# A change to a kernel

A Trainium2 kernel in raw Bass. Each change is traced through the code before it is run; then its result is given, and at the end why.

## The inputs

From the reference program:

~~~python
kernel_name = 'mk_seq_postln_d2_jaxref_r8_4bf7a7'
~~~

The reference program's inputs, by name, type and shape:

~~~text
L0_attn_x: float32 [4, 512, 128]
L0_attn_wq: float32 [1024, 128]
L0_attn_w_kv_down: float32 [64, 128]
L0_attn_w_k_up: float32 [1024, 64]
L0_attn_w_v_up: float32 [1024, 64]
L0_attn_wo: float32 [128, 1024]
L0_ffn_keys: float32 [16, 128]
L0_ffn_w1: float32 [16, 512, 128]
L0_ffn_b1: float32 [16, 512]
L0_ffn_w2: float32 [16, 128, 512]
L0_ffn_b2: float32 [16, 128]
L0_ffn_rw: float32 [16, 128]
L0_ffn_rb: float32 [16]
L1_attn_Wq: float32 [128, 128]
L1_attn_Wk: float32 [128, 128]
L1_attn_Wv: float32 [128, 128]
L1_ffn_wqkv: float32 [2, 128, 1536]
L1_ffn_q_scale: float32 [2, 64]
L1_ffn_k_scale: float32 [2, 64]
L1_ffn_wo: float32 [2, 512, 128]
L1_ffn_ln_g: float32 [2, 128]
L1_ffn_ln_b: float32 [2, 128]
L1_ffn_w1: float32 [2, 128, 682]
L1_ffn_b1: float32 [2, 682]
L1_ffn_w2: float32 [2, 341, 128]
L1_ffn_b2: float32 [2, 128]
~~~

## The kernel

This version passes the check below. Parts that the changes do not touch are left out, as marked.

~~~python
# ... lines 1 to 3 stand in the diff
from concourse import mybir
ALU = mybir.AluOpType
ACT = mybir.ActivationFunctionType
AX = mybir.AxisListType
F32 = mybir.dt.float32
BF16 = mybir.dt.bfloat16
F32R = mybir.dt.float32r
P = 128
NB = 4
S = 512
D = 128
TPB = S // P
NT = NB * TPB
EPS = 1e-5
# ... lines 18 to 24 left out
FB = FF // P
# ... lines 26 to 28 left out
QUADS = NH1 // 4
LAYERS = 2
NH2 = 8
HD2 = 64
# ... lines 33 to 35 left out
HID = 341
HB = 3
HROWS = [P, P, HID - 2 * P]
class Preloaded:
    def __init__(self, nc, ctx, io):
        self.loads = []
        def tile(name, shape, dt=F32):
            return ctx.enter_context(nc.sbuf_tensor("pre_" + name, shape, dt))
        def load(dst, src):
            self.loads.append((dst, src))
        self.w1 = tile("w1", [P, 2, FF + FB])
# ... lines 47 to 64 left out
        self.wqkv = [tile(f"wqkv{i}", [P, 3, INNER]) for i in range(LAYERS)]
        self.wo = [tile(f"wo{i}", [P, INNER // P, D]) for i in range(LAYERS)]
        self.base_c = tile("base_c", [P, TPB, 2, HD2])
        self.base_s = tile("base_s", [P, TPB, 2, HD2])
        self.qks = [tile(f"qks{i}", [P, 2, HD2]) for i in range(LAYERS)]
# ... lines 70 to 88 left out
def shift_halves(nc, keep, src, b, done):
    full = keep["xT_full"]
    nc.scalar.activation(full[0:64, b, 0:S], src[0:64, :], ACT.Copy)
    nc.scalar.activation(full[64:P, b, 1:S + 1], src[64:P, :], ACT.Copy).then_inc(done, 1)
class Norm:
    def __init__(self, nc, ctx, keep, ps, banks, ready, counts, prefix, shifted=False):
        def sb(name, shape):
            return ctx.enter_context(nc.sbuf_tensor(prefix + name, shape, F32))
        def sem(name):
            return nc.alloc_semaphore(prefix + name)
        self.nc, self.keep, self.ps, self.banks, self.ready, self.counts = nc, keep, ps, banks, ready, counts
        self.shifted = shifted
# ... lines 101 to 104 left out
        self.eps = sb("eps", [P, TPB])
        self.neg_half = sb("neg_half", [P, TPB])
# ... lines 107 to 111 left out
        self.norm_done = sem("norm_done")
        self.turn_mm = sem("turn_mm")
        self.turn_ev = sem("turn_ev")
    def pool(self, pool):
        nc = self.nc
        nc.gpsimd.memset(self.eps[:, :], EPS).then_inc(self.consts, 1)
        nc.gpsimd.memset(self.neg_half[:, :], -0.5).then_inc(self.consts, 1)
# ... lines 119 to 127 left out
    def vector(self, dve):
        nc, x = self.nc, self.keep["x"]
        def moments(b):
# ... lines 131 to 137 left out
        def normalise(b):
# ... lines 139 to 166 left out
def attention0(nc, ctx, io, keep):
    def sb(name, shape, dt=F32):
        return ctx.enter_context(nc.sbuf_tensor("a_" + name, shape, dt))
    def sem(name):
        return nc.alloc_semaphore("a_" + name)
    ps = keep["ps"]
    qk_ps = ps[:, 0, :]
    o_ps = ps[:, 6, :]
    m_ps = ps[:, 7, :]
# ... lines 176 to 195 left out
    prob = sb("prob", [P, 4, S])
# ... lines 197 to 199 left out
    ones = sb("ones", [P, P])
    x, xT, ident = keep["x"], keep["xT"], keep["ident"]
# ... lines 202 to 214 left out
    qkT_ev = sem("qkT_ev")
    s_mm = sem("s_mm")
    max_done = sem("max_done")
    exp_done = sem("exp_done")
    pT_mm = sem("pT_mm")
    pT_ev = [sem(f"pT_ev{j}") for j in range(2)]
    o_mm = sem("o_mm")
    o_ev = sem("o_ev")
# ... lines 223 to 226 left out
    y_mm = sem("y_mm")
    y_add = sem("y_add")
# ... lines 229 to 232 left out
    block = ctx.enter_context(nc.Block())
# ... lines 234 to 272 left out
        def rope_sum(n, w):
            pool.wait_ge(rope_mul, 2 * n + w + 1)
            wait_past(pool, qkT_mm, 2 * n + w - 1)
            nc.gpsimd.tensor_tensor(qk_r[:, w, :, :], qk_c[:, w, :, :], qk_s[:, w, :, :], ALU.add
                                    ).then_inc(rope_add, 1)
# ... lines 278 to 314 left out
        def copy_pT(n, p):
            act.wait_ge(pT_mm, NU * n + 2 * p + 2)
            nc.scalar.activation(probT[:, 1, 0:width(p)], ps[:, 5, 0:width(p)], ACT.Copy).then_inc(pT_ev[1], 1)
        def copy_o(n):
            act.wait_ge(o_mm, n + 1)
            wait_past(act, o_norm, n)
            nc.scalar.activation(o_sb[:, :], o_ps, ACT.Copy).then_inc(o_ev, 1)
# ... lines 322 to 366 left out
        def rowmax(n, b, p, j):
            u = 2 * p + j
            dve.wait_ge(s_mm, NU * n + u + 1)
            nc.vector.tensor_reduce(negmax[:, u:u + 1], score_ps(b, p, j)[:, 0:width(p)], AX.X, ALU.max,
                                    negate=True).then_inc(max_done, 1)
        def copy_pT(n, p):
            dve.wait_ge(pT_mm, NU * n + 2 * p + 1)
            nc.vector.tensor_copy(probT[:, 0, 0:width(p)], ps[:, 4, 0:width(p)]).then_inc(pT_ev[0], 1)
        def reciprocal(n, b):
            dve.wait_ge(exp_done, NU * (n + 1))
            wait_past(dve, r_wide, n)
            nc.vector.reciprocal(rden[:, :], den[:, b % 2, :]).then_inc(recip, 1)
        def normalise(n):
            dve.wait_ge(r_mm, n + 1)
            dve.wait_ge(o_ev, n + 1)
            wait_past(dve, y_mm, n)
            nc.vector.tensor_tensor(oT[:, :], m_ps, o_sb[:, :], ALU.mult).then_inc(o_norm, 1)
# ... lines 384 to 488 left out
        def spread(n):
            pe.wait_ge(r_wide, n + 1)
            wait_past(pe, y_add, n)
            for t in range(TPB):
                ins = nc.tensor.transpose(m_ps[:, t * P:(t + 1) * P], rden_x[:, t * P:(t + 1) * P], ident[:, :])
            ins.then_inc(r_mm, 1)
# ... lines 495 to 550 left out
    def sb(name, shape, dt=F32):
        return ctx.enter_context(nc.sbuf_tensor("m_" + name, shape, dt))
    def sem(name):
        return nc.alloc_semaphore("m_" + name)
    ps = keep["ps"]
    pre = keep["pre"]
    w1, w2, b2, iota = pre.w1, pre.w2, pre.b2, pre.iota
# ... lines 558 to 570 left out
    eps = sb("eps", [P, TPB])
    neg_half = sb("neg_half", [P, TPB])
    neg_one = sb("neg_one", [P, TPB])
    ones = sb("ones", [P, P])
# ... lines 575 to 591 left out
    hid = sb("hid", [P, 2, FB, S])
    hidp = sb("hidp", [P, 2, 2, FB, S], F32R)
    x, xT, ident = keep["x"], keep["xT"], keep["ident"]
# ... lines 595 to 604 left out
    norm_done = sem("norm_done")
# ... lines 606 to 630 left out
    gelu_done = sem("gelu_done")
# ... lines 632 to 638 left out
    block = ctx.enter_context(nc.Block())
# ... lines 640 to 654 left out
        def spread(e, k):
            sp.dma_start(gate_all[:, k, :], gates_d[bass.ds(e, 1), :].broadcast_to([P, NB * S])).then_inc(g_ld[k], 16)
# ... lines 657 to 994 left out
def attention1(nc, ctx, io, keep):
    def sb(name, shape, dt=F32):
        return ctx.enter_context(nc.sbuf_tensor("c_sb_" + name, shape, dt))
    def sem(name):
        return nc.alloc_semaphore("c_" + name)
    ps = keep["ps"]
    m_ps = ps[:, 7, :]
# ... lines 1002 to 1017 left out
    x, xT, ident = keep["x"], keep["xT"], keep["ident"]
# ... lines 1019 to 1021 left out
    v_mm = sem("v_mm")
    v_ev = sem("v_ev")
# ... lines 1024 to 1032 left out
    exp_done = sem("exp_done")
# ... lines 1034 to 1045 left out
    norm = Norm(nc, ctx, keep, ps, [0, 1, 2, 3], x_add, [QUADS * (b + 1) for b in range(NB)], "cn_", shifted=True)
    block = ctx.enter_context(nc.Block())
# ... lines 1048 to 1056 left out
        last = turn - 3
# ... lines 1058 to 1105 left out
        def copy_v(b):
            act.wait_ge(v_mm, b + 1)
            nc.scalar.activation(v_all[:, b * TPB:(b + 1) * TPB, :].rearrange("p t d -> p (t d)"), o_ps, ACT.Copy
                                 ).then_inc(v_ev, 1)
# ... lines 1110 to 1121 left out
        def copy_o(m):
            act.wait_ge(pv_mm, m + 1)
            if m:
                act.wait_ge(oT_mm, m)
            nc.scalar.activation(oT[:, :], o_ps, ACT.Copy).then_inc(oT_ev, 1)
# ... lines 1127 to 1245 left out
    def _(pe):
# ... lines 1247 to 1256 left out
        def project_v(b):
            if b:
                pe.wait_ge(v_ev, b)
# ... lines 1260 to 1264 left out
            ins.then_inc(v_mm, 1)
# ... lines 1266 to 1300 left out
        def sums(m, t):
            if t == 0:
# ... lines 1303 to 1305 left out
                pe.wait_ge(exp_done, NUNIT * (m + 1))
# ... lines 1307 to 1358 left out
                    sums(m - 1, r // 2)
        turn_o(NQ - 2)
        for t in range(TPB):
# ... lines 1362 to 1382 stand in the diff
    qk_raw = sb("qk_raw", [P, 2, INNER])
    sqr = sb("sqr", [P, 2 * INNER])
    ssq = sb("ssq", [P, 2 * NH2])
    ssqc = sb("ssqc", [P, 2 * NH2])
    rn = sb("rn", [P, TPB, 2 * NH2])
    neg_half = sb("neg_half", [P, 2 * NH2])
# ... lines 1389 to 1399 left out
    prob = sb("prob", [P, 2, 2, 2 * P])
    probT = sb("probT", [P, 2, 2, 2 * P])
    rden_x = sb("rden_x", [P, NH2, HD2])
    ones = sb("ones", [P, HD2])
    o_sb = sb("o_sb", [P, INNER])
    oT = sb("oT", [P, INNER])
    x, xs, ident = keep["x"], keep["xT_full"], keep["ident"]
    inited = sem("inited")
    tab_done = sem("tab_done")
    qk_mm = sem("qk_mm")
    v_mm = sem("v_mm")
    v_ev = sem("v_ev")
# ... lines 1412 to 1421 left out
    qkT_ev = sem("qkT_ev")
# ... lines 1423 to 1425 left out
    exp_done = sem("exp_done")
    pT_mm = sem("pT_mm")
    pT_ev = [sem(f"pT_ev{k}") for k in range(2)]
    o_mm = sem("o_mm")
    recip = sem("recip")
    o_ev = sem("o_ev")
    r_wide = sem("r_wide")
    r_mm = sem("r_mm")
# ... lines 1434 to 1454 stand in the diff
                ins = nc.gpsimd.tensor_tensor(
                    qk_s[:, :, :].rearrange("p w (g d) -> p w g d", d=HD2)[:, :, :, a:a + h],
                    raw[:, :, :, h - a:2 * h - a], tab(tab_s, t, a, a + h), ALU.mult)
            ins.then_inc(rope_mul, 1)
        def norms(n, t):
# ... lines 1460 to 1472 left out
        def widen(n):
            pool.wait_ge(recip, n + 1)
# ... lines 1475 to 1494 stand in the diff
            wait_past(act, c_mul, n)
            wait_past(act, sqr_done, n)
            nc.scalar.activation(qk_raw[:, :, :], ps[:, 0:2, :], ACT.Copy).then_inc(raw_done, 1)
        def squares(n):
            act.wait_ge(raw_done, n + 1)
            wait_past(act, ssq_sum, n)
            nc.scalar.activation(sqr[:, :], qk_raw[:, :, :].rearrange("p a n -> p (a n)"), ACT.Square
# ... lines 1502 to 1508 stand in the diff
                                 ).then_inc(qkT_ev, 1)
        def copy_kT(n, t):
            act.wait_ge(qkT_mm, 2 * n + 2)
            k4 = ps[:, 1, :].rearrange("p (a n) -> p a n", n=P)
            nc.scalar.activation(kT[:, t % 2, :, WIN:KEYS], k4, ACT.Copy).then_inc(qkT_ev, 1)
            nc.scalar.activation(kT[:, (t + 1) % 2, :, 0:WIN], k4[:, :, P - WIN:P], ACT.Copy).then_inc(qkT_ev, 1)
        def exps(n, t, k):
# ... lines 1516 to 1521 stand in the diff
                u = head(k, i)
                ins = nc.scalar.activation(prob[:, k % 2, i, WIN + c.start:2 * P],
                                           ps[:, 2 + k % 2, i * KEYS + c.start:(i + 1) * KEYS], ACT.Exp,
                                           bias=negmax[:, u:u + 1], scale=rn[:, t, u:u + 1], accum_out=den[:, t % 2, u:u + 1])
            ins.then_inc(exp_done, 1)
        def copy_pT(n, t, k):
            act.wait_ge(pT_mm, PAIRS * n + k + 1)
            c = slice(0 if t else P, 2 * P)
            nc.scalar.activation(probT[:, 1, :, c], ps[:, 5, :].rearrange("p (i c) -> p i c", i=2)[:, :, c],
                                 ACT.Copy).then_inc(pT_ev[1], 1)
        def copy_o(n):
# ... lines 1533 to 1547 stand in the diff
                copy_o(n - 1)
            copy_pT(n, t, 1)
            if n + 2 < NT:
                copy_qk(n + 2)
# ... lines 1552 to 1555 left out
            copy_pT(n, t, 3)
            if n + 1 < NT:
                copy_kT(n + 1, (t + 1) % TPB)
            if n + 2 < NT:
# ... lines 1560 to 1581 stand in the diff
                                    tab(tab_c, t, 0, HD2), ALU.mult).then_inc(c_mul, 1)
        def rope_sum(n):
            dve.wait_ge(rope_mul, n + 1)
            dve.wait_ge(c_mul, n + 1)
            wait_past(dve, qkT_mm, 2 * n)
            nc.vector.tensor_tensor(qk_r[:, :, :], qk_c[:, :, :], qk_s[:, :, :], ALU.add).then_inc(rope_add, 1)
        def squares(n):
# ... lines 1589 to 1594 left out
        def rowmax(n, t, k):
# ... lines 1596 to 1602 left out
            nc.vector.tensor_tensor(negmax[:, us], negraw[:, us], rn[:, t, us], ALU.mult).then_inc(max_done, 1)
        def copy_pT(n, t, k):
            dve.wait_ge(pT_mm, PAIRS * n + k + 1)
            c = slice(0 if t else P, 2 * P)
            nc.vector.tensor_copy(probT[:, 0, :, c], ps[:, 4, :].rearrange("p (i c) -> p i c", i=2)[:, :, c]
                                  ).then_inc(pT_ev[0], 1)
        def reciprocal(n, t):
            dve.wait_ge(exp_done, PAIRS * (n + 1))
            wait_past(dve, r_wide, n)
            nc.vector.reciprocal(rden[:, :], den[:, t % 2, :]).then_inc(recip, 1)
        def normalise(n):
            dve.wait_ge(r_mm, n + 1)
            dve.wait_ge(o_ev, n + 1)
            wait_past(dve, y_mm, n)
            nc.vector.tensor_tensor(oT[:, :], m_ps, o_sb[:, :], ALU.mult).then_inc(o_norm, 1)
# ... lines 1618 to 1628 stand in the diff
                squares(n + 1)
            copy_pT(n, t, 0)
            if n + 1 < NT:
                rope_sum(n + 1)
            rowmax(n, t, 2)
            rowmax(n, t, 3)
            if n:
                normalise(n - 1)
            copy_pT(n, t, 2)
            reciprocal(n, t)
            if n + 2 < NT:
# ... lines 1640 to 1663 stand in the diff
            src = k_n if w else qk_r[:, 0, :]
            for a in range(4):
                ins = nc.tensor.transpose(ps[:, w, a * P:(a + 1) * P], src[:, a * P:(a + 1) * P], ident[:, :])
            ins.then_inc(qkT_mm, 1)
        def scores(n, t, m):
# ... lines 1669 to 1674 stand in the diff
                                 wmask[:, 1 if t else 0, c][:, None, :].broadcast_to([P, 2, KEYS - c.start]),
                                 start=True, stop=False, skip_group_check=True)
# ... lines 1677 to 1685 left out
        def turn_p(n, t, k):
            pe.wait_ge(exp_done, PAIRS * n + k + 1)
            wait_past(pe, pT_ev[k % 2], 2 * n + k // 2)
# ... lines 1689 to 1693 left out
        def values(n, t, m):
            for j in range(2):
                pe.wait_ge(pT_ev[j], 2 * n + m + 1)
            if m == 0:
                wait_past(pe, o_ev, n)
                pe.wait_ge(v_ev, n + 1)
# ... lines 1700 to 1709 left out
        def spread(n):
            pe.wait_ge(r_wide, n + 1)
            pe.wait_ge(v_ev, min(n + 3, NT))
            wait_past(pe, y_add, n)
# ... lines 1714 to 1717 left out
        def output(n):
            pe.wait_ge(o_norm, n + 1)
            for a in range(4):
# ... lines 1721 to 1733 stand in the diff
            if n + 2 < NT:
                project_qk(n + 2, (t + 2) % TPB)
            turn_p(n, t, 0)
            turn_p(n, t, 1)
# ... lines 1738 to 1744 left out
            if n + 1 < NT:
                turn_qk(n + 1, 1)
            turn_p(n, t, 3)
            if n:
# ... lines 1749 to 1762 stand in the diff
    pre = keep["pre"]
    w1, w2, b1, lgb = pre.m_w1[layer], pre.m_w2[layer], pre.m_b1[layer], pre.m_lgb[layer]
    hT = sb("hT", [P, S])
# ... lines 1766 to 1769 left out
    eps = sb("eps", [P, TPB])
    neg_half = sb("neg_half", [P, TPB])
    hn = sb("hn", [P, TPB, D])
# ... lines 1773 to 1779 stand in the diff
    h_mm = sem("h_mm")
    stats_done = sem("stats_done")
# ... lines 1782 to 1784 left out
    hn_done = sem("hn_done")
    hn_mm = sem("hn_mm")
    hn_ev = sem("hn_ev")
    g_mm = sem("g_mm")
    a_mm = sem("a_mm")
    gelu_done = sem("gelu_done")
    hid_done = sem("hid_done")
    y_mm = sem("y_mm")
# ... lines 1793 to 1815 stand in the diff
            nc.scalar.activation(hT[64:P, 1:S], ps[64:P, 0, 0:S - 1], ACT.Copy).then_inc(x1_ev, 1)
        def copy_hn(b):
            act.wait_ge(hn_mm, b + 1)
            nc.scalar.activation(hnT[:, b % 2, :], ps[:, 2, :], ACT.Identity, scale=lgb[:, 0:1], bias=lgb[:, 1:2]
                                 ).then_inc(hn_ev, 1)
# ... lines 1821 to 1848 stand in the diff
                nc.vector.bn_stats(stats[:, b * TPB + t, :], ps[:, 1, t * P:(t + 1) * P]).then_inc(stats_done, 1)
            dve.wait_ge(stats_done, TPB * (b + 1))
# ... lines 1851 to 1853 left out
        def normalise(b):
# ... lines 1855 to 1857 left out
            for t in range(TPB):
                n = b * TPB + t
# ... lines 1860 to 1898 stand in the diff
        def turn_hn(b):
# ... lines 1900 to 1980 stand in the diff
            return ctx.enter_context(nc.sbuf_tensor("keep_" + name, shape, F32))
        def run(phase, *args):
            with nc.cleanup_on_exit(), ExitStack() as inner:
                phase(nc, inner, *args)
        ps = ctx.enter_context(nc.psum_tensor("ps", [P, 8, 512], F32))
        xT_full = tile("xT", [P, NB, S + 1])
        keep = dict(ps=ps, x=tile("x", [P, NT, D]), ident=tile("ident", [P, P]),
                    xT_full=xT_full, xT=xT_full[:, :, 1:S + 1], pre=Preloaded(nc, ctx, io))
        for phase in (attention0, experts0, attention1):
# ... lines 1990 to 1999 stand in the diff
    angle = np.arange(length, dtype=f32)[:, None] * inv[None, :].astype(f32)
    angle = np.concatenate([angle, angle], 1)
# ... lines 2002 to 2031 left out
def layouts(i):
# ... lines 2033 to 2057 left out
    b1 = np.zeros((LAYERS, 2, HB * P), np.float32)
# ... lines 2059 to 2063 left out
def kernel(**inputs):
# ... lines 2065 to 2070 left out
    io = {name: nc.dram_tensor(name, a.shape, mybir.dt.from_np(a.dtype), kind="ExternalInput").ap()
# ... lines 2072 to 2076 left out
~~~

## The check

Each version is built for the chip and then run in the instruction-level simulator with its race detector on. The run must end, and the outputs must be finite and agree with the reference within bounds. A version can fail by a data race, a semaphore race, a deadlock, NaN or inf, wrong values, a read of memory that it has not written, or a refusal by the build. The simulator fills memory that was never written with NaN and refuses most reads of bytes that still belong to an earlier tile.

## Change 1, to the kernel above

~~~diff
--- before.py
+++ after.py
@@ -1,3 +1,4 @@
+from collections import namedtuple
 from contextlib import ExitStack
 import numpy as np
 import concourse.bass as bass
@@ -1362,21 +1363,38 @@
             sums(NQ - 1, t)
         turn_o(NQ - 1)
         norm.tensor(pe)
-def local_attention(nc, ctx, io, keep, layer):
+class Tiles:
+    def __init__(self, nc, ctx):
+        self.nc, self.ctx, self.known = nc, ctx, {}
+    def tile(self, name, shape):
+        if name not in self.known:
+            self.known[name] = self.ctx.enter_context(self.nc.sbuf_tensor(name, shape, F32))
+        return self.known[name]
+Local = namedtuple("Local", "tables gpsimd scalar vector tensor qkT_ev exp_done pT_ev o_ev y_add")
+LocalPool = namedtuple("LocalPool", "clear start step")
+LocalScalar = namedtuple("LocalScalar", "start step last copy_qk squares copy_v copy_qT copy_kT")
+LocalVector = namedtuple("LocalVector", "clear start step last rope_c squares rope_sum")
+LocalTensor = namedtuple("LocalTensor", "start step last project_qk project_v turn_qk")
+Mlp = namedtuple("Mlp", "gpsimd scalar vector tensor x1_ev hn_ev hn_done gelu_done hid_done x2_ev f_norm_done")
+MlpPool = namedtuple("MlpPool", "clear deviation add_x3 final_deviation")
+MlpScalar = namedtuple("MlpScalar", "shift copy_hn batch last")
+MlpVector = namedtuple("MlpVector", "moments normalise batch last")
+MlpTensor = namedtuple("MlpTensor", "turn_x turn_h turn_hn up batch last")
+def local_attention(nc, keep, tiles, layer):
     def head(k, i):
         return 4 * (k // 2) + 2 * i + k % 2
     def keys(t):
         return slice(0 if t else WIN, KEYS)
-    def sb(name, shape, dt=F32):
-        return ctx.enter_context(nc.sbuf_tensor(f"l{layer}_sb_" + name, shape, dt))
+    def sb(name, shape):
+        return tiles.tile("l_sb_" + name, shape)
     def sem(name):
         return nc.alloc_semaphore(f"l{layer}_" + name)
     ps = keep["ps"]
     o_ps = ps[:, 6, :]
     m_ps = ps[:, 7, :]
     PAIRS = NH2 // 2
-    tab_c = sb("tab_c", [P, TPB, 2, HD2])
-    tab_s = sb("tab_s", [P, TPB, 2, HD2])
+    tab_c = sb(f"tab_c{layer}", [P, TPB, 2, HD2])
+    tab_s = sb(f"tab_s{layer}", [P, TPB, 2, HD2])
     pre = keep["pre"]
     wqkv, wo, qks = pre.wqkv[layer], pre.wo[layer], pre.qks[layer]
     base_c, base_s, wmask, identb = pre.base_c, pre.base_s, pre.wmask, pre.identb
@@ -1434,21 +1452,29 @@
     o_norm = sem("o_norm")
     y_mm = sem("y_mm")
     y_add = sem("y_add")
-    block = ctx.enter_context(nc.Block())
     def tab(tile, t, a, b):
         return tile[:, t, :, a:b][:, :, None, :].broadcast_to([P, 2, NH2, b - a])
-    def each_tile(eng, step):
-        for n in range(NT):
-            step(n, n % TPB)
-    @block.gpsimd
-    def _(pool):
-        nc.gpsimd.memset(neg_half[:, :], -0.5).then_inc(inited, 1)
-        nc.gpsimd.memset(prob[:, :, :, :], 0.0).then_inc(inited, 1)
-        nc.gpsimd.memset(ones[:, :], 1.0).then_inc(inited, 1)
-        pool.wait_ge(inited, 4)
+    def v_ps(n):
+        return m_ps if n else ps[:, 2, :]
+    def tables(eng):
+        h = HD2 // 2
+        eng.tensor_tensor(tab_c[:, :, :, :], base_c[:, :, :, :],
+                          qks[:, None, :, :].broadcast_to([P, TPB, 2, HD2]), ALU.mult).then_inc(tab_done, 1)
+        for a in (0, h):
+            eng.tensor_tensor(tab_s[:, :, :, a:a + h], base_s[:, :, :, a:a + h],
+                              qks[:, None, :, h - a:2 * h - a].broadcast_to([P, TPB, 2, h]), ALU.mult
+                              ).then_inc(tab_done, 1)
+    def gpsimd(pool):
+        def clear():
+            nc.gpsimd.memset(neg_half[:, :], -0.5).then_inc(inited, 1)
+            nc.gpsimd.memset(prob[:, :, :, :], 0.0).then_inc(inited, 1)
+            nc.gpsimd.memset(ones[:, :], 1.0).then_inc(inited, 1)
+            pool.wait_ge(inited, 4)
         h = HD2 // 2
         raw = qk_raw[:, :, :].rearrange("p w (g d) -> p w g d", d=HD2)
         def rope_s(n, t):
+            if n == 0:
+                pool.wait_ge(tab_done, 3)
             pool.wait_ge(raw_done, n + 1)
             wait_past(pool, rope_add, n)
             for a in (0, h):
@@ -1475,20 +1501,18 @@
             wait_past(pool, r_mm, n)
             nc.gpsimd.tensor_tensor(rden_x[:, :, :], rden[:, :, None].broadcast_to([P, NH2, HD2]),
                                     ones[:, None, :].broadcast_to([P, NH2, HD2]), ALU.mult).then_inc(r_wide, 1)
-        pool.wait_ge(tab_done, 3)
-        rope_s(0, 0)
-        norms(0, 0)
-        rope_s(1, 1)
-        def step(n, t):
+        def start():
+            rope_s(0, 0)
+            norms(0, 0)
+            rope_s(1, 1)
+        def step(n):
             if n + 1 < NT:
-                norms(n + 1, (t + 1) % TPB)
+                norms(n + 1, (n + 1) % TPB)
             widen(n)
             if n + 2 < NT:
-                rope_s(n + 2, (t + 2) % TPB)
-        each_tile(pool, step)
-    @block.scalar
-    def _(act):
-        act.wait_ge(inited, 4)
+                rope_s(n + 2, (n + 2) % TPB)
+        return LocalPool(clear, start, step)
+    def scalar(act):
         def copy_qk(n):
             act.wait_ge(qk_mm, n + 1)
             wait_past(act, rope_mul, n)
@@ -1502,7 +1526,7 @@
                                  ).then_inc(sqr_done, 1)
         def copy_v(n, t):
             act.wait_ge(v_mm, n + 1)
-            nc.scalar.activation(v[:, t, :], m_ps, ACT.Copy).then_inc(v_ev, 1)
+            nc.scalar.activation(v[:, t, :], v_ps(n), ACT.Copy).then_inc(v_ev, 1)
         def copy_qT(n, t):
             act.wait_ge(qkT_mm, 2 * n + 1)
             nc.scalar.activation(qT[:, t % 2, :, :], ps[:, 0, :].rearrange("p (a n) -> p a n", n=P), ACT.Copy
@@ -1516,6 +1540,8 @@
             c = keys(t)
             j = PAIRS * n + k
             act.wait_ge(max_done, j + 1)
+            if layer == 0 and n == 0 and k == 0:
+                act.wait_ge(inited, 4)
             if k == 0:
                 wait_past(act, recip, n - 1)
             for i in range(2):
@@ -1533,15 +1559,17 @@
             act.wait_ge(o_mm, n + 1)
             wait_past(act, o_norm, n)
             nc.scalar.activation(o_sb[:, :], o_ps, ACT.Copy).then_inc(o_ev, 1)
-        copy_qk(0)
-        squares(0)
-        copy_v(0, 0)
-        copy_qk(1)
-        copy_qT(0, 0)
-        copy_kT(0, 0)
-        squares(1)
-        copy_v(1, 1)
-        def step(n, t):
+        def start():
+            copy_qk(0)
+            squares(0)
+            copy_v(0, 0)
+            copy_qk(1)
+            copy_qT(0, 0)
+            copy_kT(0, 0)
+            squares(1)
+            copy_v(1, 1)
+        def step(n):
+            t = n % TPB
             exps(n, t, 0)
             exps(n, t, 1)
             if n:
@@ -1560,22 +1588,26 @@
                 squares(n + 2)
             if n + 2 < NT:
                 copy_v(n + 2, (t + 2) % TPB)
-        each_tile(act, step)
-        copy_o(NT - 1)
-    @block.vector
-    def _(dve):
-        nc.vector.memset(xs[64:P, :, 0:1], 0.0).then_inc(inited, 1)
-        dve.wait_ge(inited, 4)
-        h = HD2 // 2
-        nc.vector.tensor_tensor(tab_c[:, :, :, :], base_c[:, :, :, :],
-                                qks[:, None, :, :].broadcast_to([P, TPB, 2, HD2]), ALU.mult).then_inc(tab_done, 1)
-        for a in (0, h):
-            nc.vector.tensor_tensor(tab_s[:, :, :, a:a + h], base_s[:, :, :, a:a + h],
-                                    qks[:, None, :, h - a:2 * h - a].broadcast_to([P, TPB, 2, h]), ALU.mult
-                                    ).then_inc(tab_done, 1)
-        dve.wait_ge(tab_done, 3)
+        def last(mlp):
+            n, t = NT - 1, TPB - 1
+            exps(n, t, 0)
+            exps(n, t, 1)
+            copy_o(n - 1)
+            copy_pT(n, t, 1)
+            mlp.shift(0)
+            exps(n, t, 2)
+            exps(n, t, 3)
+            copy_pT(n, t, 3)
+            copy_o(n)
+            mlp.copy_hn(0)
+        return LocalScalar(start, step, last, copy_qk, squares, copy_v, copy_qT, copy_kT)
+    def vector(dve):
+        def clear():
+            nc.vector.memset(xs[64:P, :, 0:1], 0.0).then_inc(inited, 1)
         raw = qk_raw[:, :, :].rearrange("p w (g d) -> p w g d", d=HD2)
         def rope_c(n, t):
+            if n == 0:
+                dve.wait_ge(tab_done, 3)
             dve.wait_ge(raw_done, n + 1)
             wait_past(dve, rope_add, n)
             nc.vector.tensor_tensor(qk_c[:, :, :].rearrange("p w (g d) -> p w g d", d=HD2), raw,
@@ -1618,11 +1650,13 @@
         def add_y(n):
             dve.wait_ge(y_mm, n + 1)
             nc.vector.tensor_tensor(x[:, n, :], m_ps[:, 0:D], x[:, n, :], ALU.add).then_inc(y_add, 1)
-        rope_c(0, 0)
-        squares(0)
-        rope_sum(0)
-        rope_c(1, 1)
-        def step(n, t):
+        def start():
+            rope_c(0, 0)
+            squares(0)
+            rope_sum(0)
+            rope_c(1, 1)
+        def step(n):
+            t = n % TPB
             rowmax(n, t, 0)
             rowmax(n, t, 1)
             if n + 1 < NT:
@@ -1640,24 +1674,46 @@
                 rope_c(n + 2, (t + 2) % TPB)
             if n:
                 add_y(n - 1)
-        each_tile(dve, step)
-        normalise(NT - 1)
-        add_y(NT - 1)
-    @block.tensor
-    def _(pe):
-        pe.wait_ge(inited, 4)
+        def last(mlp):
+            n, t = NT - 1, TPB - 1
+            rowmax(n, t, 0)
+            rowmax(n, t, 1)
+            copy_pT(n, t, 0)
+            rowmax(n, t, 2)
+            rowmax(n, t, 3)
+            normalise(n - 1)
+            copy_pT(n, t, 2)
+            reciprocal(n, t)
+            mlp.moments(0)
+            add_y(n - 1)
+            mlp.normalise(0)
+            normalise(n)
+            add_y(n)
+        return LocalVector(clear, start, step, last, rope_c, squares, rope_sum)
+    def tensor(pe, ahead):
         def shifted(n, t):
             return xs[:, n // TPB, t * P:(t + 1) * P]
         def project_qk(n, t):
+            if n == 0 and ahead is None:
+                pe.wait_ge(inited, 4)
+            elif n == 0:
+                pe.wait_ge(ahead.x1_ev, 2 * NB)
+                pe.wait_ge(ahead.hn_done, NB)
+            if ahead is not None:
+                pe.wait_ge(ahead.x2_ev, n // TPB + 1)
             wait_past(pe, raw_done, n)
             wait_past(pe, qkT_ev, 3 * (n - 1))
             for w in range(2):
                 ins = nc.tensor.matmul(ps[:, w, :], shifted(n, t), wqkv[:, w, :], start=True, stop=True)
             ins.then_inc(qk_mm, 1)
         def project_v(n, t):
+            if n == 0 and ahead is not None:
+                pe.wait_ge(ahead.hn_ev, NB)
+            if n == 1 and ahead is not None:
+                pe.wait_ge(ahead.x2_ev, NB)
             wait_past(pe, y_add, n - 2)
             wait_past(pe, v_ev, n)
-            nc.tensor.matmul(m_ps, shifted(n, t), wqkv[:, 2, :], start=True, stop=True).then_inc(v_mm, 1)
+            nc.tensor.matmul(v_ps(n), shifted(n, t), wqkv[:, 2, :], start=True, stop=True).then_inc(v_mm, 1)
         def turn_qk(n, w):
             pe.wait_ge(raw_done, min(n + 2, NT))
             pe.wait_ge(qk_norm if w else rope_add, n + 1)
@@ -1669,6 +1725,11 @@
             c = keys(t)
             if m == 0:
                 pe.wait_ge(qkT_ev, 3 * n + 3)
+            if n == 0 and m == 0:
+                pe.wait_ge(v_ev, 1)
+                if ahead is not None:
+                    pe.wait_ge(ahead.gelu_done, HB * NB)
+                    pe.wait_ge(ahead.hid_done, HB * NB)
             wait_past(pe, exp_done, PAIRS * n + 2 * m)
             for j in range(2):
                 nc.tensor.matmul(ps[:, 2 + j, 0:2 * KEYS].rearrange("p (i c) -> p i c", i=2)[:, :, c], identb[:, :],
@@ -1721,13 +1782,15 @@
                 ins = nc.tensor.matmul(m_ps[:, 0:D], oT[:, a * P:(a + 1) * P], wo[:, a, :],
                                        start=(a == 0), stop=(a == 3))
             ins.then_inc(y_mm, 1)
-        project_qk(0, 0)
-        project_v(0, 0)
-        project_qk(1, 1)
-        project_v(1, 1)
-        turn_qk(0, 0)
-        turn_qk(0, 1)
-        def step(n, t):
+        def start():
+            project_qk(0, 0)
+            project_v(0, 0)
+            project_qk(1, 1)
+            project_v(1, 1)
+            turn_qk(0, 0)
+            turn_qk(0, 1)
+        def step(n):
+            t = n % TPB
             scores(n, t, 0)
             if n:
                 values(n - 1, (t - 1) % TPB, 1)
@@ -1749,14 +1812,32 @@
                 output(n - 1)
             if n + 2 < NT:
                 project_v(n + 2, (t + 2) % TPB)
-        each_tile(pe, step)
-        values(NT - 1, TPB - 1, 1)
-        spread(NT - 1)
-        output(NT - 1)
-def gated_mlp(nc, ctx, io, keep, layer):
+        def last(mlp):
+            n, t = NT - 1, TPB - 1
+            scores(n, t, 0)
+            values(n - 1, t - 1, 1)
+            mlp.turn_x(0)
+            turn_p(n, t, 0)
+            turn_p(n, t, 1)
+            scores(n, t, 1)
+            values(n, t, 0)
+            spread(n - 1)
+            mlp.turn_h(0)
+            turn_p(n, t, 2)
+            turn_p(n, t, 3)
+            output(n - 1)
+            values(n, t, 1)
+            spread(n)
+            mlp.turn_x(1)
+            mlp.turn_hn(0)
+            mlp.up(0, 0)
+            output(n)
+        return LocalTensor(start, step, last, project_qk, project_v, turn_qk)
+    return Local(tables, gpsimd, scalar, vector, tensor, qkT_ev, exp_done, pT_ev, o_ev, y_add)
+def gated_mlp(nc, keep, tiles, layer):
     onward = layer + 1 < LAYERS
-    def sb(name, shape, dt=F32):
-        return ctx.enter_context(nc.sbuf_tensor(f"g{layer}_sb_" + name, shape, dt))
+    def sb(name, shape):
+        return tiles.tile("g_sb_" + name, shape)
     def sem(name):
         return nc.alloc_semaphore(f"g{layer}_" + name)
     ps = keep["ps"]
@@ -1773,7 +1854,12 @@
     hnT = sb("hnT", [P, 2, S])
     gl = sb("gl", [P, 2, S])
     hid = sb("hid", [P, 2, HB, S])
-    x, xT, ident = keep["x"], keep["xT"], keep["ident"]
+    x, x3, ident = keep["x"], keep["x3"], keep["ident"]
+    LAST = NB - 1
+    f_stats = sb("f_stats", [P, NT, 6])
+    f_mv = sb("f_mv", [P, NT, 2])
+    f_var = sb("f_var", [P, NT])
+    f_rstd = sb("f_rstd", [P, NT])
     inited = sem("inited")
     x1_mm = sem("x1_mm")
     x1_ev = sem("x1_ev")
@@ -1793,23 +1879,37 @@
     y_add = sem("y_add")
     x2_mm = sem("x2_mm")
     x2_ev = sem("x2_ev")
-    block = ctx.enter_context(nc.Block())
-    @block.gpsimd
-    def _(pool):
-        nc.gpsimd.memset(eps[:, :], EPS).then_inc(inited, 1)
-        nc.gpsimd.memset(neg_half[:, :], -0.5).then_inc(inited, 1)
-        nc.gpsimd.memset(hT[:, 0:1], 0.0).then_inc(inited, 1)
-        nc.gpsimd.memset(hid[:, :, HB - 1, :], 1.0).then_inc(inited, 1)
-        pool.wait_ge(inited, 4)
-        for b in range(NB):
+    x3_add = sem("x3_add")
+    f_stats_done = sem("f_stats_done")
+    f_mv_done = sem("f_mv_done")
+    f_var_done = sem("f_var_done")
+    f_rstd_done = sem("f_rstd_done")
+    f_norm_done = sem("f_norm_done")
+    def gpsimd(pool):
+        def clear():
+            nc.gpsimd.memset(eps[:, :], EPS).then_inc(inited, 1)
+            nc.gpsimd.memset(neg_half[:, :], -0.5).then_inc(inited, 1)
+            nc.gpsimd.memset(hT[:, 0:1], 0.0).then_inc(inited, 1)
+            nc.gpsimd.memset(hid[:, :, HB - 1, :], 1.0).then_inc(inited, 1)
+            pool.wait_ge(inited, 4)
+        def deviation(b):
             t = slice(b * TPB, (b + 1) * TPB)
             pool.wait_ge(mv_done, b + 1)
             nc.gpsimd.tensor_tensor(var[:, t], mv[:, t, 1], eps[:, :], ALU.add).then_inc(var_done, 1)
             pool.wait_ge(var_done, b + 1)
             nc.gpsimd.tensor_tensor(rstd[:, t], var[:, t], neg_half[:, :], ALU.pow).then_inc(rstd_done, 1)
-    @block.scalar
-    def _(act):
-        act.wait_ge(inited, 4)
+        def add_x3(b):
+            ts = slice(b * TPB, (b + 1) * TPB)
+            pool.wait_ge(x1_mm, b + 1)
+            nc.gpsimd.tensor_tensor(x[:, ts, :], x[:, ts, :], x3[:, ts, :], ALU.add).then_inc(x3_add, 1)
+        def final_deviation(b):
+            t = slice(b * TPB, (b + 1) * TPB)
+            pool.wait_ge(f_mv_done, b + 1)
+            nc.gpsimd.tensor_tensor(f_var[:, t], f_mv[:, t, 1], eps[:, :], ALU.add).then_inc(f_var_done, 1)
+            pool.wait_ge(f_var_done, b + 1)
+            nc.gpsimd.tensor_tensor(f_rstd[:, t], f_var[:, t], neg_half[:, :], ALU.pow).then_inc(f_rstd_done, 1)
+        return MlpPool(clear, deviation, add_x3, final_deviation)
+    def scalar(act):
         def shift(b):
             act.wait_ge(x1_mm, b + 1)
             nc.scalar.activation(hT[0:64, :], ps[0:64, 0, :], ACT.Copy).then_inc(x1_ev, 1)
@@ -1821,28 +1921,39 @@
         def copy_x2(b):
             act.wait_ge(x2_mm, b + 1)
             shift_halves(nc, keep, ps[:, 7, :], b, x2_ev)
-        shift(0)
-        copy_hn(0)
-        for b in range(NB):
+        def gelu(b, k):
+            r = HROWS[k]
+            n = b * HB + k
+            act.wait_ge(g_mm, n + 1)
+            if n >= 2:
+                act.wait_ge(hid_done, n - 1)
+            nc.scalar.activation(gl[0:r, n % 2, :], ps[0:r, 3 + n % 2, :], ACT.Gelu, bias=b1[0:r, 1, k:k + 1]
+                                 ).then_inc(gelu_done, 1)
+        def batch(b):
             if b + 1 < NB:
                 shift(b + 1)
             for k in range(HB):
-                r = HROWS[k]
-                n = b * HB + k
-                act.wait_ge(g_mm, n + 1)
-                if n >= 2:
-                    act.wait_ge(hid_done, n - 1)
-                nc.scalar.activation(gl[0:r, n % 2, :], ps[0:r, 3 + n % 2, :], ACT.Gelu, bias=b1[0:r, 1, k:k + 1]
-                                     ).then_inc(gelu_done, 1)
+                gelu(b, k)
             if b + 1 < NB:
                 copy_hn(b + 1)
             if onward and b:
                 copy_x2(b - 1)
-        if onward:
-            copy_x2(NB - 1)
-    @block.vector
-    def _(dve):
-        dve.wait_ge(inited, 4)
+        def last(local):
+            local.copy_qk(0)
+            local.squares(0)
+            gelu(LAST, 0)
+            local.copy_v(0, 0)
+            gelu(LAST, 1)
+            gelu(LAST, 2)
+            copy_x2(LAST - 1)
+            local.copy_qk(1)
+            local.copy_qT(0, 0)
+            copy_x2(LAST)
+            local.copy_kT(0, 0)
+            local.squares(1)
+            local.copy_v(1, 1)
+        return MlpScalar(shift, copy_hn, batch, last)
+    def vector(dve):
         def moments(b):
             dve.wait_ge(h_mm, b + 1)
             for t in range(TPB):
@@ -1860,39 +1971,92 @@
                 ins = nc.vector.tensor_scalar(hn[:, t, :], ps[:, 1, t * P:(t + 1) * P], mv[:, n, 0:1],
                                               rstd[:, n:n + 1], ALU.subtract, ALU.mult)
             ins.then_inc(hn_done, 1)
-        moments(0)
-        normalise(0)
-        for b in range(NB):
-            for k in range(HB):
-                r = HROWS[k]
-                n = b * HB + k
-                if b + 1 < NB and k == 1:
-                    moments(b + 1)
-                if b + 1 < NB and k == 2:
-                    normalise(b + 1)
-                dve.wait_ge(gelu_done, n + 1)
-                dve.wait_ge(a_mm, n + 1)
-                if k == 0 and b >= 2:
-                    dve.wait_ge(y_mm, b - 1)
-                nc.vector.scalar_tensor_tensor(hid[0:r, b % 2, k, :], ps[0:r, 5 + n % 2, :], b1[0:r, 0, k:k + 1],
-                                               gl[0:r, n % 2, :], ALU.add, ALU.mult).then_inc(hid_done, 1)
+        def gate(b, k):
+            r = HROWS[k]
+            n = b * HB + k
+            dve.wait_ge(gelu_done, n + 1)
+            dve.wait_ge(a_mm, n + 1)
+            if n == 0 and layer == 0:
+                dve.wait_ge(inited, 4)
+            if k == 0 and b >= 2:
+                dve.wait_ge(y_mm, b - 1)
+            nc.vector.scalar_tensor_tensor(hid[0:r, b % 2, k, :], ps[0:r, 5 + n % 2, :], b1[0:r, 0, k:k + 1],
+                                           gl[0:r, n % 2, :], ALU.add, ALU.mult).then_inc(hid_done, 1)
+        def add(b):
             dve.wait_ge(y_mm, b + 1)
+            if not onward:
+                dve.wait_ge(x3_add, b + 1)
             ts = slice(b * TPB, (b + 1) * TPB)
             nc.vector.tensor_tensor(x[:, ts, :], ps[:, 7, :].rearrange("p (t d) -> p t d", d=D), x[:, ts, :],
                                     ALU.add).then_inc(y_add, 1)
-    @block.tensor
-    def _(pe):
+        def final_moments(b):
+            for n in range(b * TPB, (b + 1) * TPB):
+                if b == LAST:
+                    dve.wait_ge(y_add, n - LAST * TPB + LAST + 1)
+                else:
+                    dve.wait_ge(y_add, b + 1)
+                nc.vector.bn_stats(f_stats[:, n, :], x[:, n, :]).then_inc(f_stats_done, 1)
+            dve.wait_ge(f_stats_done, TPB * (b + 1))
+            for n in range(b * TPB, (b + 1) * TPB):
+                ins = nc.vector.bn_aggr(f_mv[:, n, :], f_stats[:, n, :])
+            ins.then_inc(f_mv_done, 1)
+        def final_norm(b):
+            dve.wait_ge(f_rstd_done, b + 1)
+            for n in range(b * TPB, (b + 1) * TPB):
+                ins = nc.vector.tensor_scalar(x[:, n, :], x[:, n, :], f_mv[:, n, 0:1], f_rstd[:, n:n + 1],
+                                              ALU.subtract, ALU.mult)
+            ins.then_inc(f_norm_done, 1)
+        def add_tiles():
+            dve.wait_ge(x3_add, NB)
+            for t in range(TPB):
+                n = LAST * TPB + t
+                dve.wait_ge(y_mm, LAST + t + 1)
+                nc.vector.tensor_tensor(x[:, n, :], ps[:, 7, t * P:(t + 1) * P], x[:, n, :], ALU.add
+                                        ).then_inc(y_add, 1)
+        def batch(b):
+            gate(b, 0)
+            if not onward and b:
+                final_moments(b - 1)
+            if b + 1 < NB:
+                moments(b + 1)
+            gate(b, 1)
+            if b + 1 < NB:
+                normalise(b + 1)
+            gate(b, 2)
+            if not onward and b:
+                final_norm(b - 1)
+            if onward or b < LAST:
+                add(b)
+            else:
+                add_tiles()
+                final_moments(b)
+                final_norm(b)
+        def last(local):
+            local.rope_c(0, 0)
+            gate(LAST, 0)
+            local.squares(0)
+            gate(LAST, 1)
+            gate(LAST, 2)
+            local.rope_sum(0)
+            add(LAST)
+            local.rope_c(1, 1)
+        return MlpVector(moments, normalise, batch, last)
+    def tensor(pe, ahead):
         def turn(bank, src, done):
             for t in range(TPB):
                 ins = nc.tensor.transpose(ps[:, bank, t * P:(t + 1) * P], src(t), ident[:, :])
             ins.then_inc(done, 1)
         def turn_x(b):
+            pe.wait_ge(ahead.y_add, TPB * (b + 1))
             if b:
                 pe.wait_ge(x1_ev, 2 * b)
+            else:
+                pe.wait_ge(ahead.qkT_ev, 3 * NT)
             turn(0, lambda t: x[:, b * TPB + t, :], x1_mm)
         def turn_h(b):
             pe.wait_ge(x1_ev, 2 * (b + 1))
-            pe.wait_ge(inited, 3)
+            if layer == 0:
+                pe.wait_ge(inited, 3)
             if b:
                 pe.wait_ge(hn_done, b)
             turn(1, lambda t: hT[:, t * P:(t + 1) * P], h_mm)
@@ -1900,81 +2064,168 @@
             pe.wait_ge(hn_done, b + 1)
             if b:
                 pe.wait_ge(hn_ev, b)
+            else:
+                pe.wait_ge(ahead.exp_done, NH2 // 2 * NT)
             turn(2, lambda t: hn[:, t, :], hn_mm)
-        def up(b):
-            for k in range(HB):
-                if k == 1 and b + 1 < NB:
-                    turn_h(b + 1)
-                r = HROWS[k]
-                n = b * HB + k
-                if k == 0:
-                    pe.wait_ge(hn_ev, b + 1)
-                if n >= 2:
-                    pe.wait_ge(gelu_done, n - 1)
-                nc.tensor.matmul(ps[0:r, 3 + n % 2, :], w1[:, 1, k * P:k * P + r], hnT[:, b % 2, :],
-                                 start=True, stop=True).then_inc(g_mm, 1)
-                if n >= 2:
-                    pe.wait_ge(hid_done, n - 1)
-                nc.tensor.matmul(ps[0:r, 5 + n % 2, :], w1[:, 0, k * P:k * P + r], hnT[:, b % 2, :],
-                                 start=True, stop=True).then_inc(a_mm, 1)
+        def up(b, k):
+            r = HROWS[k]
+            n = b * HB + k
+            if k == 0:
+                pe.wait_ge(hn_ev, b + 1)
+            if n >= 2:
+                pe.wait_ge(gelu_done, n - 1)
+            else:
+                pe.wait_ge(ahead.exp_done, NH2 // 2 * NT)
+                pe.wait_ge(ahead.pT_ev[0], 2 * NT)
+            nc.tensor.matmul(ps[0:r, 3 + n % 2, :], w1[:, 1, k * P:k * P + r], hnT[:, b % 2, :],
+                             start=True, stop=True).then_inc(g_mm, 1)
+            if n >= 2:
+                pe.wait_ge(hid_done, n - 1)
+            else:
+                pe.wait_ge(ahead.pT_ev[1], 2 * NT)
+                pe.wait_ge(ahead.o_ev, NT)
+            nc.tensor.matmul(ps[0:r, 5 + n % 2, :], w1[:, 0, k * P:k * P + r], hnT[:, b % 2, :],
+                             start=True, stop=True).then_inc(a_mm, 1)
         def down(b):
             pe.wait_ge(hid_done, HB * (b + 1))
             if b:
                 pe.wait_ge(y_add, b)
                 if onward:
                     pe.wait_ge(x2_ev, b)
+            else:
+                pe.wait_ge(ahead.y_add, NT)
             for t in range(TPB):
                 for k in range(HB):
                     r = HROWS[k] + (k == HB - 1)
                     ins = nc.tensor.matmul(ps[:, 7, t * P:(t + 1) * P], hid[0:r, b % 2, k, t * P:(t + 1) * P],
                                            w2[0:r, k, :], start=(k == 0), stop=(k == HB - 1))
+                if b == LAST and not onward and t + 1 < TPB:
+                    ins.then_inc(y_mm, 1)
             ins.then_inc(y_mm, 1)
         def turn_x2(b):
             pe.wait_ge(y_add, b + 1)
             turn(7, lambda t: x[:, b * TPB + t, :], x2_mm)
-        turn_x(0)
-        turn_h(0)
-        turn_hn(0)
-        for b in range(NB):
-            if b + 1 < NB:
+        def batch(b):
+            if b and b + 1 < NB:
                 turn_x(b + 1)
-            up(b)
+            for k in range(HB):
+                if k == 1 and b + 1 < NB:
+                    turn_h(b + 1)
+                if b or k:
+                    up(b, k)
             if onward and b:
                 turn_x2(b - 1)
             if b + 1 < NB:
                 turn_hn(b + 1)
             down(b)
-        if onward:
-            turn_x2(NB - 1)
+        def last(local):
+            local.project_qk(0, 0)
+            for k in range(HB):
+                up(LAST, k)
+            local.project_v(0, 0)
+            turn_x2(LAST - 1)
+            local.project_qk(1, 1)
+            down(LAST)
+            local.turn_qk(0, 0)
+            turn_x2(LAST)
+            local.turn_qk(0, 1)
+            local.project_v(1, 1)
+        return MlpTensor(turn_x, turn_h, turn_hn, up, batch, last)
+    return Mlp(gpsimd, scalar, vector, tensor, x1_ev, hn_ev, hn_done, gelu_done, hid_done, x2_ev, f_norm_done)
+def layers(nc, ctx, io, keep, out):
+    tiles = Tiles(nc, ctx)
+    locals_ = [local_attention(nc, keep, tiles, i) for i in range(LAYERS)]
+    mlps = [gated_mlp(nc, keep, tiles, i) for i in range(LAYERS)]
+    stored = nc.alloc_semaphore("f_stored")
+    block = ctx.enter_context(nc.Block())
+    @block.gpsimd
+    def _(pool):
+        local, mlp = [a.gpsimd(pool) for a in locals_], [a.gpsimd(pool) for a in mlps]
+        local[0].clear()
+        mlp[0].clear()
+        local[0].start()
+        for n in range(NT):
+            local[0].step(n)
+        mlp[0].deviation(0)
+        mlp[0].deviation(1)
+        locals_[1].tables(nc.gpsimd)
+        mlp[0].deviation(2)
+        mlp[0].deviation(3)
+        local[1].start()
+        for n in range(NT):
+            local[1].step(n)
+        mlp[1].deviation(0)
+        mlp[1].add_x3(0)
+        mlp[1].deviation(1)
+        mlp[1].add_x3(1)
+        for b in range(1, NB):
+            mlp[1].final_deviation(b - 1)
+            if b + 1 < NB:
+                mlp[1].deviation(b + 1)
+                mlp[1].add_x3(b + 1)
+        mlp[1].final_deviation(NB - 1)
+    @block.scalar
+    def _(act):
+        local, mlp = [a.scalar(act) for a in locals_], [a.scalar(act) for a in mlps]
+        local[0].start()
+        for n in range(NT - 1):
+            local[0].step(n)
+        local[0].last(mlp[0])
+        for b in range(NB - 1):
+            mlp[0].batch(b)
+        mlp[0].last(local[1])
+        for n in range(NT - 1):
+            local[1].step(n)
+        local[1].last(mlp[1])
+        for b in range(NB):
+            mlp[1].batch(b)
+    @block.vector
+    def _(dve):
+        local, mlp = [a.vector(dve) for a in locals_], [a.vector(dve) for a in mlps]
+        local[0].clear()
+        locals_[0].tables(nc.vector)
+        local[0].start()
+        for n in range(NT - 1):
+            local[0].step(n)
+        local[0].last(mlp[0])
+        for b in range(NB - 1):
+            mlp[0].batch(b)
+        mlp[0].last(local[1])
+        for n in range(NT - 1):
+            local[1].step(n)
+        local[1].last(mlp[1])
+        for b in range(NB):
+            mlp[1].batch(b)
+    @block.tensor
+    def _(pe):
+        local = [locals_[0].tensor(pe, None), locals_[1].tensor(pe, mlps[0])]
+        mlp = [mlps[i].tensor(pe, locals_[i]) for i in range(LAYERS)]
+        local[0].start()
+        for n in range(NT - 1):
+            local[0].step(n)
+        local[0].last(mlp[0])
+        for b in range(NB - 1):
+            mlp[0].batch(b)
+        mlp[0].last(local[1])
+        for n in range(NT - 1):
+            local[1].step(n)
+        local[1].last(mlp[1])
+        for b in range(NB):
+            mlp[1].batch(b)
+    @block.sync
+    def _(sp):
+        x = keep["x"]
+        for b in range(NB):
+            ts = slice(b * TPB, (b + 1) * TPB)
+            sp.wait_ge(mlps[1].f_norm_done, b + 1)
+            sp.dma_start(out[b].rearrange("(t p) d -> p t d", p=P), x[:, ts, :]).then_inc(stored, 16)
+        sp.wait_ge(stored, 16 * NB)
 def save_x(nc, ctx, keep):
     saved = nc.alloc_semaphore("x3_saved")
     block = ctx.enter_context(nc.Block())
     @block.vector
     def _(dve):
         nc.vector.tensor_copy(keep["x3"][:, :, :], keep["x"][:, :, :]).then_inc(saved, 1)
-def finish(nc, ctx, keep, out):
-    ps = keep["ps"]
-    summed = nc.alloc_semaphore("f_summed")
-    stored = nc.alloc_semaphore("f_stored")
-    norm = Norm(nc, ctx, keep, ps, [0, 1, 2, 3], summed, [1, 2, 3, 4], "fn_")
-    block = ctx.enter_context(nc.Block())
-    x, x3 = keep["x"], keep["x3"]
-    @block.gpsimd
-    def _(pool):
-        norm.pool(pool)
-    @block.vector
-    def _(dve):
-        for b in range(NB):
-            ts = slice(b * TPB, (b + 1) * TPB)
-            nc.vector.tensor_tensor(x[:, ts, :], x[:, ts, :], x3[:, ts, :], ALU.add).then_inc(summed, 1)
-        norm.vector(dve)
-    @block.sync
-    def _(sp):
-        for b in range(NB):
-            ts = slice(b * TPB, (b + 1) * TPB)
-            sp.wait_ge(norm.norm_done, b + 1)
-            sp.dma_start(out[b].rearrange("(t p) d -> p t d", p=P), x[:, ts, :]).then_inc(stored, 16)
-        sp.wait_ge(stored, 16 * NB)
 def program(nc, io, out):
     with ExitStack() as ctx:
         def tile(name, shape):
@@ -1990,10 +2241,7 @@
             run(phase, io, keep)
         keep["x3"] = tile("x3", [P, NT, D])
         run(save_x, keep)
-        for layer in range(LAYERS):
-            run(local_attention, io, keep, layer)
-            run(gated_mlp, io, keep, layer)
-        run(finish, keep, out)
+        run(layers, io, keep, out)
 def rotary(length, width):
     f32 = np.float32
     inv = f32(1.0) / f32(10000.0) ** (np.arange(0, width, 2, dtype=f32) / f32(width))
~~~

### Trace

1. Hunks, in order.
- Import of `namedtuple`; `Tiles` caches SBUF tensors by name, so layers share `l_sb_*` and `g_sb_*`. Only `tab_c{layer}` and `tab_s{layer}` stay per layer.
- `local_attention`: the block becomes closures. `inited` waits move, `tables` may run on GpSimd, and `v_ps(n)` puts V of tile 0 in bank 2. `last(mlp)` interleaves the next MLP.
- `gated_mlp`: closures again, with new `x3_add`, `f_*` semaphores, `f_stats`, `f_mv`, `f_var`, `f_rstd`, `add_tiles`, and extra `y_mm` increments. PE gets cross-phase bank waits through `ahead`.
- `layers` replaces the per-layer phases. `finish` goes, and the sync queue stores `x`.

2. Names and shapes. The fields of `Local`, `LocalScalar`, `LocalVector`, `LocalTensor`, `Mlp` and `MlpTensor` match the order of the return tuples. `keep["x3"]` is set before `run(layers, ...)`. Pool's new operands (`x`, `x3`, `f_mv`, `f_var`, `f_rstd`, base and scale tables, `tab_c1`, `tab_s1`) are all SBUF, so the no-PSUM rule for GpSimd holds. Closed. The SBUF total cannot be formed from the printed lines.

3. Are cleared constants safe without the repeated `inited` waits? Pool memsets `neg_half`, `prob`, `ones`, then waits `inited` 4, whose fourth increment is DVE's `xs[64:P, :, 0:1]`. PE waits 4 in `project_qk(0, 0)` of layer 0, and ACT waits 4 at its first `exps`. For the MLP, `hT[:, 0:1]` is also written by `shift` on ACT with no direct wait. Pool passes its own `pool.wait_ge(inited, 4)` before `local[0].start()`, and ACT's `shift(0)` follows `exps`, which depend on Pool's `rn`. Ordered. `gate(0, 0)` waits 4 in layer 0. Layer 1 reuses the zeros and the ones row: `shift_halves` writes columns 1 to S of the upper half, and `gate` writes only 85 rows of `hid[..., HB - 1, :]`. Closed.

4. Tables of layer 1. Pool writes `tab_c1` and `tab_s1` with three increments. `rope_s(0)` and `rope_c(0)` each wait `tab_done` 3, on Pool as well, as the cores' independence requires. Closed.

5. Attention to MLP, PE `last`, n=15.
- `turn_x(0)` writes bank 0 after `qkT_ev` 3*16 = 48; `copy_qT` gives one and `copy_kT` two per tile. This frees bank 1 for `turn_h(0)` too.
- `turn_hn(0)` in bank 2 waits `exp_done` 64.
- `up(0, 0)` uses banks 3 and 5, `up(0, 1)` banks 4 and 6; both wait `pT_ev` 32 on each side and `o_ev` 16.
- `down(0)` in bank 7 waits `ahead.y_add` 16.
Is there a cycle? `up(0, 0)` needs `hn_ev` 1. ACT issues `copy_o(15)` then `copy_hn(0)`. DVE issues `add_y(14)`, whose `output(14)` PE already issued, then `mlp.normalise(0)`. `output(15)` needs `normalise(15)`, whose `r_mm` 16 comes from the earlier `spread(15)`. No cycle.

6. MLP to attention, `mlp[0].last(local[1])`.
- `project_qk(0, 0)` waits `x1_ev` 8, `hn_done` 4, `x2_ev` 1: banks 0 and 1 free, `xs` of batch 0 written.
- `up(3, 2)`, n=11, waits `gelu_done` 10 and `hid_done` 10, given by `gelu(3, 0)` and `gate(3, 0)`, both ahead of ACT's `copy_v(0, 0)` and DVE's later work.
- `project_v(0, 0)` in bank 2 waits `hn_ev` 4. `project_v(1, 1)` in bank 7 waits `x2_ev` 4.
- `down(3)` waits `x2_ev` 3; ACT runs `copy_x2(2)` before `copy_qk(1)`.
- `turn_qk(0, 0)` waits `raw_done` 2 and `rope_add` 1, neither needing `turn_x2(3)`.
- `scores` for tile 0 wait `v_ev` 1, `gelu_done` 12, `hid_done` 12, freeing banks 2 to 6.
Closed.

7. Shared buffers across layers: can layer 1 overwrite `qk_raw`, `kT`, `rn`, `hid` or `gl` early? The last layer-0 `widen(15)` follows `recip` 16, hence `exp_done` 64, and the MLP chain orders all four engines after it. `hid[1]` read by layer 0's `down(3)` is rewritten long after `y_mm` 4. Closed.

8. The last addition of `x3`. Pool waits `x1_mm` b+1, so PE has read `x`, then adds; DVE's `add(b)` waits `x3_add` b+1. Pool's order for b=1 is `final_deviation(0)`, then `deviation(2)`. DVE's batch 1 runs `final_moments(0)` before `normalise(2)`, so no deadlock follows. In batch 2, `final_moments(1)` likewise precedes `normalise(3)`; in batch 3, `final_deviation(2)` follows `add_x3(3)`. Closed.

9. The tile-wise end, batch 3 of layer 1. `down(3)` writes `ps[:, 7, t * P:(t + 1) * P]` with three matmuls per t and, by `if b == LAST and not onward and t + 1 < TPB: ins.then_inc(y_mm, 1)`, increments after each tile: 4, 5, 6, and 7 at the end. DVE waits `y_mm, LAST + t + 1`, that is 4, 5, 6, 7, so counts and bytes match. Where is PE when DVE reads tile 0? At `y_mm` 4 PE has no wait before t=1: the loop goes straight to `ps[:, 7, 128:256]`. DVE meanwhile reads `ps[:, 7, 0:128]`. Both touch bank 7 across all 128 partitions (D = P = 128).
The columns are disjoint, but the Trainium skill's PSUM page says a TensorE write and a VectorE read on one bank and quadrant at the same time raise `PSUM_COLLISION`, even at disjoint columns, and return wrong reads. It asks for a guard by bank, not by address.

10. Does another line order that pair? `dve.wait_ge(x3_add, NB)` may delay DVE, but nothing requires `x3_add` 4 to come after `down(3)`: `add_x3(3)` waits `x1_mm` 4, `final_deviation(1)` and `deviation(3)`. `deviation(3)` is needed by `normalise(3)` in DVE's batch 2, and `x3` work follows it directly, so it is normally early. PE waits `y_add` 3 only at the head of `down`. So tile 0's read and tiles 1 to 3's writes are unordered. Elsewhere, as in `add(b)`, the single increment after the whole bank keeps them apart.

11. Remaining places. `final_moments(3)` waits `y_add` 4 to 7, which `add_tiles` supplies (3 + 4). `final_norm` waits `f_rstd_done`, and the store waits `f_norm_done` b+1 and ends at 64. Closed.

12. Weighing: handovers, counts and shared tiles close. The one fault found is PE writing bank 7 for tile t+1 while DVE reads tile t of that bank, on all quadrants. It should show as a bank conflict if the detector judges by bank; if it judges by bytes, the version passes, and that leaves real doubt.

Verdict before the run: it fails with a data race (chance of passing: 45 in 100).

### Result

The version failed with a data race.

~~~text
PsumBankConflict: PSUM bank conflict (core 0): DVE READ(ps) and the earlier PE WRITE(ps) both use PSUM bank 7, partitions 0-31, and nothing orders them: the earlier instruction is PE instruction #7575 and engine DVE is only synchronized with PE instructions through #7566.
Prior Instruction I-15328 :  PE Matmult out=[dt.float32@ps_set+3968:[[4096, 128], [1, 128]]] in=[dt.float32@pre_m_w21_set+256:[[384, 86], [1, 128]], dt.float32@g_sb_hid_set+2944:[[3072, 86], [1, 128]]] start_tensor_calc=False stop_tensor_calc=True tile_size=(128, 128) tile_position=(0, 0)  update:S[g1_y_mm]++1
Current Instruction I-12092 : DVE TensorTensor wait:S[g1_y_mm]>=4 out=[dt.float32@keep_x_set+1536:[[2048, 128], [1, 128]]] in=[dt.float32@ps_set+3584:[[4096, 128], [1, 128]], dt.float32@keep_x_set+1536:[[2048, 128], [1, 128]]] op=AluOpType.add  update:S[g1_y_add]++1
~~~

## Trying a fix

Step 9 found it: `g1_y_mm` >= 4 releases DVE's tile 0 read (ps offset 3584, bank 7), covering PE through #7566, while PE #7575 writes tile 3's columns (offset 3968 = 3584 + 384). The four tiles need separate banks.

~~~diff
--- before.py
+++ after.py
@@ -2012,5 +2012,5 @@
                 n = LAST * TPB + t
                 dve.wait_ge(y_mm, LAST + t + 1)
-                nc.vector.tensor_tensor(x[:, n, :], ps[:, 7, t * P:(t + 1) * P], x[:, n, :], ALU.add
+                nc.vector.tensor_tensor(x[:, n, :], ps[:, 4 + t, t * P:(t + 1) * P], x[:, n, :], ALU.add
                                         ).then_inc(y_add, 1)
         def batch(b):
@@ -2098,5 +2098,6 @@
                 for k in range(HB):
                     r = HROWS[k] + (k == HB - 1)
-                    ins = nc.tensor.matmul(ps[:, 7, t * P:(t + 1) * P], hid[0:r, b % 2, k, t * P:(t + 1) * P],
+                    bank = 4 + t if b == LAST and not onward else 7
+                    ins = nc.tensor.matmul(ps[:, bank, t * P:(t + 1) * P], hid[0:r, b % 2, k, t * P:(t + 1) * P],
                                            w2[0:r, k, :], start=(k == 0), stop=(k == HB - 1))
                 if b == LAST and not onward and t + 1 < TPB:
~~~

Tiles 0 to 3 now use banks 4 to 7, so each read meets only finished writes. Reusing banks 4 to 6 is the new risk: `down(3)` waits `hid_done` 12, after every `gate`, and each `gate` waited for its `gelu_done`; `y_add` 3 frees bank 7. No count or allocation changes. A later fault hidden by the stopped run is possible but unlikely, since the remaining steps are few. Chance of passing: 92 in 100.

The patched version passed the check.

The run confirms that with tiles 0 to 3 in banks 4 to 7 the check finds nothing unordered, and that reusing banks 4 to 6 behind `hid_done` 12 holds; the patched version was not run on a chip. It cures the fault. The per-tile `y_mm` increments, and with them the overlap of DVE's adds with PE's later tiles, remain, so nothing of the change is given up. Separate banks are one cure and not the only one: a single `y_mm` increment after the whole bank would also order the pair, but it would give up that overlap.

## Why change 1 failed

The rule is the one on the Trainium skill's PSUM page, which the message applies: two engines on one bank and quadrant must be ordered, whatever the columns. Before the change, one `y_mm` increment after the whole bank, and `dve.wait_ge(y_mm, b + 1)`, kept the two apart. That page reports an error and wrong reads on trn2, so a chip can be hit too wherever the two accesses overlap in time (not run).

The trace in hindsight. The forecast of a data race was right. Steps 9 and 10 decided it and hold: neither `x3_add` nor `y_add` orders the pair. One reason in the trace is false: step 4 says the cores' independence requires Pool's wait on `tab_done`, but every operand there starts at partition 0 and spans all 128 partitions, so each core reads only partitions it wrote itself; the wait is there, and no count or handover depends on that reason. Recounted: `y_mm` 4 to 7, `qkT_ev` 48, `exp_done` 64 and `stored` 64 hold. Step 3's reliance on Pool's `rn` rests on `norms`, whose body is left out. Step 12's doubt is settled: for two engines in PSUM, as here, the check judges by bank and quadrant, not by bytes. The patched version changed only the bank of the last four tiles and kept every wait and increment, so the closures of steps 3 to 8 stand in the simulator.

To carry over. When one completion increment per PSUM bank is split into several so that VectorE or ScalarE may start earlier, check that each matmul still to come writes another bank or other quadrants, or is ordered after that engine's access by a wait. Other columns of the same bank and quadrants are not enough.
